# A change to a kernel

A Trainium2 kernel in Tile for eight cores. Each change is traced through the code before it is run; then its result is given, and at the end why.

## The inputs

From the reference program:

~~~python
kernel_name = 'mk_conv_preact_d1_conv_nchw256_20b66c'
_drawn_inputs = setup_float32
def setup_float32(seed: int = 0):
    np.random.seed(seed)
    _w = jnp.asarray
    def _rec_inputs():
        import jax
        import jax.numpy as jnp
        _gk = jax.random.key(0)
        x = -2.928e-05 + 0.1 * jax.random.normal(jax.random.fold_in(_gk, 1), (4, 256, 64, 64), jnp.float32)
        return x
    x = _rec_inputs()
    def _L0_conv_setup():
        import jax, jax.numpy as jnp
        import numpy as np
        B, C, H, W = (4, 256, 64, 64)
        CI = C // 2
        EPS = 1e-05
        key = jax.random.key(0)
        ks = jax.random.split(key, 3)
        return {'x': jax.random.normal(ks[0], (B, C, H, W), dtype=jnp.float32) * 0.1, 'g_w': jax.random.normal(ks[1], (CI, C), dtype=jnp.float32) * 0.05, 'g_b': jnp.zeros((CI,), dtype=jnp.float32), 'W_w': jax.random.normal(ks[2], (C, CI), dtype=jnp.float32) * 0.05, 'W_b': jnp.zeros((C,), dtype=jnp.float32), 'gamma': jnp.ones((C,), dtype=jnp.float32), 'beta': jnp.zeros((C,), dtype=jnp.float32)}
    _L0_conv_all = _L0_conv_setup()
    _L0_conv_in = {k: v for k, v in _L0_conv_all.items() if k in ('g_w', 'g_b', 'W_w', 'W_b', 'gamma', 'beta', )}
    del _L0_conv_all
    return {
        "x": x,
        "L0_conv_g_w": _L0_conv_in["g_w"],
        "L0_conv_g_b": _L0_conv_in["g_b"],
        "L0_conv_W_w": _L0_conv_in["W_w"],
        "L0_conv_W_b": _L0_conv_in["W_b"],
        "L0_conv_gamma": _L0_conv_in["gamma"],
        "L0_conv_beta": _L0_conv_in["beta"],
    }
def setup_float32(seed=0):
    import zlib
    import numpy as np
    out = dict(_drawn_inputs(seed))
    spreads = {'L0_conv_g_b': (0.0, 0.1),
     'L0_conv_W_b': (0.0, 0.1),
     'L0_conv_gamma': (1.0, 0.2),
     'L0_conv_beta': (0.0, 0.1)}
    factors = {}
    for name, (base, spread) in spreads.items():
        noise = np.random.default_rng([zlib.crc32(name.encode()), seed]).standard_normal(out[name].shape)
        drawn = base * np.exp(spread * noise) if base else spread * noise
        out[name] = jnp.asarray(drawn.astype(out[name].dtype))
    for name, factor in factors.items():
        out[name] = (out[name] * factor).astype(out[name].dtype)
    return out
def setup_inputs():
    return {k: jnp.asarray(v).astype(jnp.bfloat16) for k, v in setup_float32(0).items()}
~~~

## The kernel

This version passes the check below.

~~~python
import numpy as np
import concourse.bass as bass
from concourse import mybir
from concourse.libnrt import get_dma_mask_from_physical, logical_to_physical_core_id, PhysicalAddress
F32 = mybir.dt.float32
BF = mybir.dt.bfloat16
AF = mybir.ActivationFunctionType
ALU = mybir.AluOpType
AX = mybir.AxisListType
PS = bass.MemoryType.PSUM
POOL = mybir.EngineType.Pool
NP = 4096
NTOT = 4 * NP
S_SH, T_SH, N_MID = 46.0, -34.0, 256.0
DIRECT = {0: [0, 1, 4, 5], 1: [1, 4, 5], 2: [2, 3, 6, 7], 3: [3, 6, 7], 4: [6, 7], 5: [6, 7], 6: [], 7: []}
def input_shard_spec():
    return {}
def kernel(tc, ins, outs):
    nc = tc.nc
    x, out = ins["x"], outs[0]
    xv = x.rearrange("b (h p) y w -> p b h (y w)", p=128)
    ov = out.rearrange("b (h p) y w -> p b h (y w)", p=128)
    with tc.tile_pool(name="keep", bufs=1) as kp, tc.tile_pool(name="wk", bufs=2) as wk, \
            tc.tile_pool(name="sm", bufs=4) as sm, \
            tc.tile_pool(name="pf", bufs=2, space=PS) as pf, \
            tc.tile_pool(name="pa", bufs=4, space=PS) as pa:
        def ftile():
            return pf.tile([128, 1024], F32, name="f", tag="f")
        def atile():
            return pa.tile([128, 512], F32, name="acc", tag="acc")
        pid = nc.partition_id()
        batch = pid // 2
        half = pid % 2
        nhalf = (pid + 1) % 2
        offs = [half * 2048, half * 2048 + 1024, nhalf * 1024 + 1024, nhalf * 3072]
        xs = kp.tile([128, 2, NP], BF, name="xs")
        for g in range(4):
            for k in range(2 if g == 3 else 1):
                w = 512 if g == 3 else 1024
                nc.sync.dma_start(out=xs[:, :, g * 1024 + k * 512:g * 1024 + k * 512 + w],
                                  in_=xv[:, bass.ds(batch, 1), :, bass.ds(offs[g] + k * 512, w)])
        gwr = kp.tile([128, 256], BF, name="gwr")
        nc.sync.dma_start(out=gwr[:], in_=ins["L0_conv_g_w"][:, :])
        wwr = kp.tile([128, 2, 128], BF, name="wwr")
        nc.sync.dma_start(out=wwr[:], in_=ins["L0_conv_W_w"].rearrange("(h p) c -> p h c", p=128))
        gb2 = kp.tile([128, 2, 2], BF, name="gb2")
        nc.sync.dma_start(out=gb2[:, 0, :], in_=ins["L0_conv_gamma"].rearrange("(h p) -> p h", p=128))
        nc.sync.dma_start(out=gb2[:, 1, :], in_=ins["L0_conv_beta"].rearrange("(h p) -> p h", p=128))
        xr = kp.tile([128, 3, 2, NP], BF, name="xr")
        for b in range(2):
            for h in range(2):
                nc.sync.dma_start(out=xr[:, b, h, :], in_=xv[:, b + 1, h, :])
        cs = kp.tile([128, 2, 128], F32, name="cs")
        nc.gpsimd.memset(cs[:, 0], 0.125)
        nc.gpsimd.memset(cs[:, 1], 1.0)
        cgv = cs[:, 0].rearrange("p (j i) -> p j i", i=8)
        nc.gpsimd.affine_select(cgv, cgv, pattern=[[-8, 16], [0, 8]], compare_op=ALU.is_ge, fill=0.0, base=0, channel_multiplier=1)
        nc.gpsimd.affine_select(cgv, cgv, pattern=[[8, 16], [0, 8]], compare_op=ALU.is_ge, fill=0.0, base=7, channel_multiplier=-1)
        cg = kp.tile([128, 128], BF, name="cg")
        nc.gpsimd.tensor_copy(cg[:], cs[:, 0])
        nc.gpsimd.affine_select(cs[:, 1], cs[:, 1], pattern=[[-1, 128]], compare_op=ALU.is_equal, fill=0.0, base=0, channel_multiplier=1)
        idb = kp.tile([128, 128], BF, name="idb")
        nc.gpsimd.tensor_copy(idb[:], cs[:, 1])
        mhalf = kp.tile([128, 128], BF, name="mhalf")
        nc.gpsimd.memset(mhalf[:], -0.5)
        eps = kp.tile([128, 1], F32, name="eps")
        nc.vector.memset(eps[:], 1e-5)
        oneb = kp.tile([128, 1], BF, name="oneb")
        nc.vector.memset(oneb[:], 1.0)
        mh = kp.tile([128, 2], F32, name="mh")
        nc.vector.memset(mh[:], -0.5)
        wbias = kp.tile([128, 1], F32, name="wbias")
        nc.vector.memset(wbias[:], T_SH - N_MID / 2)
        st = kp.tile([128, 8, 6], F32, name="st")
        sa = kp.tile([128, 5], F32, name="sa")
        p1s = atile()
        for g in range(4):
            sl = slice(g * 1024, (g + 1) * 1024)
            for k in range(2):
                nc.vector.bn_stats(st[:, g * 2 + k, :], xs[:, 0, g * 1024 + k * 512:g * 1024 + (k + 1) * 512])
            for k in range(2 if g == 3 else 1):
                w = 512 if g == 3 else 1024
                junk = wk.tile([128, 1024], BF, name="junk", bufs=2)
                nc.scalar.activation(junk[:, :w], xs[:, 1, g * 1024 + k * 512:g * 1024 + k * 512 + w], AF.Square, accum_out=sa[:, g + k:g + k + 1])
            for k in range(2):
                nc.tensor.matmul(p1s[:], cg[:], xs[:, 1, g * 1024 + k * 512:g * 1024 + (k + 1) * 512],
                                 start=(g == 0 and k == 0), stop=(g == 3 and k == 1))
        s1 = kp.tile([128, 1], F32, name="s1")
        junk = wk.tile([128, 1024], BF, name="junk", bufs=2)
        nc.scalar.activation(junk[:, 0:512], p1s[:], AF.Identity, accum_out=s1[:])
        mv = kp.tile([128, 2, 2], F32, name="mv")
        nc.vector.tensor_reduce(mv[:, 1, 1:2], sa[:], axis=AX.X, op=ALU.add)
        nc.vector.bn_aggr(mv[:, 0, :], st[:].rearrange("p k s -> p (k s)"))
        msq = kp.tile([128, 1], F32, name="msq")
        nc.vector.tensor_tensor(msq[:], mv[:, 0, 0:1], mv[:, 0, 0:1], ALU.mult)
        nc.vector.tensor_tensor(mv[:, 0, 1:2], mv[:, 0, 1:2], msq[:], ALU.add)
        nc.vector.tensor_scalar(mv[:, 1, 1:2], mv[:, 1, 1:2], 1.0 / NP, None, op0=ALU.mult)
        nc.vector.memset(mv[:, 1, 0:1], 0.0)
        pg = atile()
        nc.tensor.matmul(pg[:, 0:4], cs[:, 0], mv[:].rearrange("p h s -> p (h s)"), start=True, stop=True)
        gm = kp.tile([128, 2, 2], F32, name="gm")
        nc.vector.tensor_copy(gm[:].rearrange("p h s -> p (h s)"), pg[:, :4])
        nc.vector.tensor_scalar(gm[:, 1, 0:1], s1[:], 1.0 / NP, None, op0=ALU.mult)
        ab = kp.tile([128, 2, 2], F32, name="ab")
        va = kp.tile([128, 2], F32, name="va")
        nc.vector.tensor_tensor(va[:], gm[:, :, 0], gm[:, :, 0], ALU.mult)
        nc.vector.scalar_tensor_tensor(va[:], gm[:, :, 1], 1e-5, va[:], op0=ALU.add, op1=ALU.subtract)
        nc.gpsimd.tensor_tensor(ab[:, 0, :], va[:], mh[:], ALU.pow)
        nc.vector.scalar_tensor_tensor(ab[:, 1, :], gm[:, :, 0], -1.0, ab[:, 0, :], op0=ALU.mult, op1=ALU.mult)
        aball = kp.tile([128, 8, 4], F32, name="aball")
        nc.gpsimd.memset(aball[:], 0.0)
        with tc.collective(replica_groups=[list(range(8))], shared_outs=[aball[:]], sems=1) as cc:
            cc.remote_dma_broadcast_einops(aball[:], ab[:].rearrange("p s h -> p (s h)"), remote_sem=cc.sems[0], repeat="R p f -> S p R f")
            cc.wait_inc(cc.sems[0], 16, acquire=[aball[:]], expected_ns=2000)
        gwT = kp.tile([128, 2, 128], BF, name="gwT")
        WT = kp.tile([128, 2, 128], BF, name="WT")
        for h in range(2):
            pt = atile()
            ptb = pt[:].bitcast(BF)
            nc.tensor.transpose(ptb[:, :128], gwr[:, h * 128:(h + 1) * 128], idb[:])
            nc.tensor.transpose(ptb[:, 128:256], wwr[:, h, :], idb[:])
            nc.scalar.copy(gwT[:, h, :], ptb[:, :128])
            nc.scalar.copy(WT[:, h, :], ptb[:, 128:256])
        UP = kp.tile([128, 16384], BF, name="UP")
        u = UP[:, 0:8192].rearrange("p (h n) -> p h n", h=2)
        phr = UP[:, 8192:16384].bitcast(F32)
        rb = kp.tile([128, 32], F32, name="rb")
        nn = kp.tile([128, 32], F32, name="nn")
        wcol = kp.tile([128, 32], F32, name="wcol")
        gk = kp.tile([128, 32, 132], BF, name="gk")
        def prelude(g):
            sl = slice(g * 1024, (g + 1) * 1024)
            eng = nc.vector if g % 2 == 0 else nc.gpsimd
            for h in range(2):
                eng.tensor_scalar(u[:, h, sl], xs[:, h, sl], ab[:, 0, h:h + 1], ab[:, 1, h:h + 1], op0=ALU.mult, op1=ALU.add)
            u2 = xr[:, 2, :, sl]
            for h in range(2):
                if g != 2:
                    eng.tensor_tensor(u2[:, h, :], u[:, h, sl], u[:, h, sl], ALU.mult)
                else:
                    nc.scalar.activation(u2[:, h, :], xs[:, h, sl], AF.Square, scale=ab[:, 0, h:h + 1], bias=ab[:, 1, h:h + 1])
        def norms(g):
            u2 = xr[:, 2, :, g * 1024:(g + 1) * 1024]
            pn = atile()
            for k in range(8):
                for h in range(2):
                    nc.tensor.matmul(pn[:, k:k + 1], u2[:, h, k * 128:(k + 1) * 128], oneb[:], start=(h == 0), stop=(h == 1))
            ts = slice(g * 8, (g + 1) * 8)
            nc.vector.tensor_scalar(rb[:, ts], pn[:, :8], -0.5, S_SH, op0=ALU.mult, op1=ALU.add)
            nc.vector.tensor_scalar(nn[:, ts], pn[:, :8], N_MID + 130.0, None, op0=ALU.min)
            nc.scalar.activation(wcol[:, ts], nn[:, ts], AF.Exp, bias=wbias[:], scale=0.5)
            nc.vector.tensor_copy(gk[:, ts, 128:129], wcol[:, ts].unsqueeze(2))
        def shifts(g):
            u2 = xr[:, 2, :, g * 1024:(g + 1) * 1024]
            for k in range(2):
                f = atile()
                for h in range(2):
                    nc.tensor.matmul(f[:], mhalf[:], u2[:, h, k * 512:(k + 1) * 512], start=(h == 0), stop=(h == 1))
                nc.scalar.copy(phr[:, g * 1024 + k * 512:g * 1024 + (k + 1) * 512], f[:])
        def values(g):
            for k4 in range(2):
                f = atile()
                t4 = g * 8 + k4 * 4
                for k in range(4):
                    for h in range(2):
                        nc.tensor.matmul(f[:, k * 128:(k + 1) * 128], u[:, h, (t4 + k) * 128:(t4 + k + 1) * 128], gwT[:, h, :], start=(h == 0), stop=(h == 1))
                nc.vector.tensor_tensor(gk[:, t4:t4 + 4, 0:128], f[:].rearrange("p (k c) -> p k c", k=4),
                                        wcol[:, t4:t4 + 4].unsqueeze(2).broadcast_to([128, 4, 128]), ALU.mult)
        for g in (0, 2, 1, 3):
            prelude(g)
        psend = kp.tile([128, 16, 129], F32, name="psend")
        precv = kp.tile([128, 16, 129], F32, name="precv")
        yT = kp.tile([128, 4, 512], BF, name="yT")
        ws = kp.tile([128, 2, 5, 6], F32, name="ws")
        wsall = kp.tile([128, 8, 60], F32, name="wsall")
        T = {}
        loads = [(h, k) for h in range(2) for k in range(2)]
        def qkdiag(j):
            e = wk.tile([128, 4, 512], BF, name="e", bufs=4)
            t = wk.tile([128, 16, 128], BF, name="T", bufs=9)
            keys, low = [], []
            for tt in range(2):
                f = ftile()
                for i in range(2):
                    r = tt * 2 + i
                    k0, c0 = j * 512 + r * 128, r * 128
                    fr = f[:, i * 512 + c0:(i + 1) * 512]
                    for h in range(2):
                        nc.tensor.matmul(fr, u[:, h, k0:k0 + 128], u[:, h, k0:(j + 1) * 512], start=(h == 0), stop=(h == 1))
                    fs = wk.tile([128, 512], F32, name="fs", tag="fs")
                    nc.vector.tensor_tensor(fs[:, c0:], fr, phr[:, k0:(j + 1) * 512], ALU.add)
                    nc.scalar.activation(e[:, r, c0:], fs[:, c0:], AF.Exp, bias=rb[:, j * 4 + r:j * 4 + r + 1])
                    keys.append((j * 4 + r, lambda q, r=r: e[:, r, q * 128:(q + 1) * 128], tuple(range(r, 4))))
                    if r < 3:
                        nc.sync.dma_start_transpose(out=t[:, r * 4 + r + 1:r * 4 + 4, :], in_=e[:, r, c0 + 128:])
            for c in range(1, 4):
                low.append((j * 4 + c, lambda q, c=c: t[:, q * 4 + c, :], tuple(range(c))))
            return keys, low
        def qkb(j, b):
            cj = slice(j * 512, (j + 1) * 512)
            e = wk.tile([128, 4, 512], BF, name="e", bufs=4)
            for tt in range(2):
                f = ftile()
                for i in range(2):
                    k0 = b * 512 + (tt * 2 + i) * 128
                    for h in range(2):
                        nc.tensor.matmul(f[:, i * 512:(i + 1) * 512], u[:, h, k0:k0 + 128], u[:, h, cj], start=(h == 0), stop=(h == 1))
                fs = wk.tile([128, 2, 512], F32, name="fs", tag="fs")
                nc.vector.tensor_tensor(fs[:], f[:].rearrange("p (i n) -> p i n", i=2),
                                        phr[:, cj].unsqueeze(1).broadcast_to([128, 2, 512]), ALU.add)
                for i in range(2):
                    kt = b * 4 + tt * 2 + i
                    nc.scalar.activation(e[:, tt * 2 + i, :], fs[:, i, :], AF.Exp, bias=rb[:, kt:kt + 1])
            t = wk.tile([128, 4, 4, 128], BF, name="T", bufs=9)
            nc.sync.dma_start_transpose(out=t[:].rearrange("p q c r -> p (q c) r"), in_=e[:].rearrange("p t n -> p (t n)"))
            T[(j, b)] = t
            if j > 1 and loads:
                lh, lk = loads.pop(0)
                lsl = slice(lk * 2048, (lk + 1) * 2048)
                tc.keep_in_program_order(nc.sync.dma_start(out=xr[:, 2, lh, lsl], in_=xv[:, 3, lh, lsl]))
            return [(b * 4 + t_, lambda q, e=e, t_=t_: e[:, t_, q * 128:(q + 1) * 128], (0, 1, 2, 3)) for t_ in range(4)]
        def tkeys(j, only=None):
            keys = []
            for (a, b), t in T.items():
                if b == j and only in (None, a):
                    keys += [(a * 4 + c, lambda q, t=t, c=c: t[:, q, c, :], (0, 1, 2, 3)) for c in range(4)]
            return keys
        def av(keys, acc, first, last, qs=(0, 1, 2, 3)):
            mm = [(kt, q, lhs) for kt, lhs, kq in keys for q in kq if q in qs]
            for n, (kt, q, lhs) in enumerate(mm):
                start = first and all(m[1] // 2 != q // 2 for m in mm[:n])
                stop = last and all(m[1] // 2 != q // 2 for m in mm[n + 1:])
                nc.tensor.matmul(acc[q // 2][:, (q % 2) * 256:(q % 2) * 256 + 129], lhs(q), gk[:, kt, :129], start=start, stop=stop)
        def aview(a):
            return a[:].rearrange("p (q c) -> p q c", q=2)[:, :, 0:129]
        stat_no = [0]
        def normalise(j, parts, q0=0):
            s, n = j - 4, 2 * len(parts)
            z = wk.tile([128, 4, 129], F32, name="z", bufs=1)
            for i, p in enumerate(parts):
                nc.vector.tensor_tensor(z[:, 2 * i:2 * i + 2, :], p, precv[:, s * 4 + q0 + 2 * i:s * 4 + q0 + 2 * i + 2, :], ALU.add)
            rd = sm.tile([128, 4, 1], F32, name="rd")
            nc.vector.tensor_scalar(z[:, :n, 128:129], z[:, :n, 128:129], 1e-37, None, op0=ALU.max)
            nc.vector.reciprocal(rd[:, :n], z[:, :n, 128:129])
            y = wk.tile([128, 4, 128], BF, name="y")
            if j == 4:
                nc.vector.tensor_tensor(y[:, :n], z[:, :n, 0:128], rd[:, :n].broadcast_to([128, n, 128]), ALU.mult)
            else:
                for q in range(n):
                    nc.scalar.activation(y[:, q, :], z[:, q, 0:128], AF.Copy, scale=rd[:, q, :])
            return y, rd
        def project(j, y, n=4, q0=0):
            s = j - 4
            f = ftile()
            fb = f[:, 0:512].bitcast(BF)
            for q in range(n):
                nc.tensor.transpose(fb[:, q * 128:(q + 1) * 128], y[:, q, :], idb[:])
            yt = yT[:, s, q0 * 128:(q0 + n) * 128]
            nc.vector.tensor_copy(yt, fb[:, 0:n * 128])
        def stats(j, n=4, q0=0):
            yt = yT[:, j - 4, q0 * 128:(q0 + n) * 128]
            f = ftile()
            for h in range(2):
                nc.tensor.matmul(f[:, h * 512:h * 512 + n * 128], WT[:, h, :], yt, start=True, stop=True)
            for h in range(2):
                nc.vector.bn_stats(ws[:, h, stat_no[0], :], f[:, h * 512:h * 512 + n * 128])
            stat_no[0] += 1
        def views(acc):
            return [aview(a) for a in acc]
        yall = UP[:].rearrange("p (r n) -> p r n", r=8)
        def arms():
            for arm in tc.SwitchCoreId([POOL], n=128):
                log = arm.logical
                base = log - log % 8
                def to(r):
                    me = logical_to_physical_core_id(log, 0)
                    ph = logical_to_physical_core_id(base + r, 0)
                    pa_ = PhysicalAddress.from_phys(ph)
                    mask = 0xFFFF if ph == me else get_dma_mask_from_physical(me, ph)
                    return dict(pid=pa_.pnc, routing_id=pa_.rid, dma_engine_mask=mask)
                n0 = 0
                for r in range(8):
                    a_, b_ = logical_to_physical_core_id(base + r, 0), logical_to_physical_core_id(base, 0)
                    n0 += 16 if a_ == b_ else bin(get_dma_mask_from_physical(a_, b_)).count("1")
                yield log % 8, to, n0
        PEO = mybir.EngineType.PE
        yp = kp.tile([128, 8, 129], F32, name="yp")
        def new():
            return [atile(), atile()]
        def send(j, acc):
            for i in range(2):
                nc.vector.tensor_copy(psend[:, j * 4 + 2 * i:j * 4 + 2 * i + 2, :], aview(acc[i]))
        def keep(j, acc):
            for i in range(2):
                q0 = (j - 4) * 4 + 2 * i
                nc.scalar.copy(yp[:, q0:q0 + 2, :], aview(acc[i]))
        with tc.manual_schedule(engines={PEO}):
            norms(0)
            shifts(0)
            k00, l00 = qkdiag(0)
            values(0)
            k01 = qkb(0, 1)
            norms(2)
            values(2)
            acc0 = new()
            av(k00, acc0, True, False)
            k04 = qkb(0, 4)
            av(k01, acc0, False, False)
            k05 = qkb(0, 5)
            av(k04, acc0, False, False)
            av(l00, acc0, False, False)
            k11, l11 = qkdiag(1)
            av(k05, acc0, False, True)
            send(0, acc0)
            k14 = qkb(1, 4)
            acc1 = new()
            av(k11, acc1, True, False)
            av(tkeys(1, 0), acc1, False, False)
            norms(1)
            k15 = qkb(1, 5)
            shifts(1)
            av(k14, acc1, False, False)
            av(l11, acc1, False, False)
            values(1)
            norms(3)
            shifts(2)
            k22, l22 = qkdiag(2)
            av(k15, acc1, False, True)
            send(1, acc1)
            k23 = qkb(2, 3)
            acc2 = new()
            av(k22, acc2, True, False)
            values(3)
            k26 = qkb(2, 6)
            av(k23, acc2, False, False)
            accp = new()
            av(tkeys(4, 0), accp, True, False)
            k27 = qkb(2, 7)
            av(k26, acc2, False, False)
            av(tkeys(4, 1), accp, False, True)
            keep(4, accp)
            k33, l33 = qkdiag(3)
            av(l22, acc2, False, False)
            av(k27, acc2, False, True)
            send(2, acc2)
            accp = new()
            av(tkeys(5, 0), accp, True, False)
            k36 = qkb(3, 6)
            acc3 = new()
            av(k33, acc3, True, False)
            av(tkeys(3, 2), acc3, False, False)
            k37 = qkb(3, 7)
            av(k36, acc3, False, False)
            av(l33, acc3, False, False)
            av(tkeys(5, 1), accp, False, True)
            keep(5, accp)
            av(k37, acc3, False, True)
            send(3, acc3)
        tiles = [(b, gg, h) for b in range(4) for gg in range(4) for h in range(2)]
        def res(b, gg, h):
            sl = slice(gg * 1024, (gg + 1) * 1024)
            return xs[:, h, sl] if b == 0 else xr[:, b - 1, h, sl]
        A1 = kp.tile([128, 4, 2], F32, name="A1")
        for b in range(4):
            nc.gpsimd.tensor_scalar(A1[:, b, :], aball[:, 2 * b, 0:2], 1.0, None, op0=ALU.add)
        for b, gg, h in tiles:
            nc.gpsimd.tensor_scalar(res(b, gg, h), res(b, gg, h), A1[:, b, h:h + 1], aball[:, 2 * b, 2 + h:3 + h], op0=ALU.mult, op1=ALU.add)
        tc.keep_in_program_order(nc.gpsimd.memset(wsall[:], 0.0))
        with tc.collective(replica_groups=[list(range(8))], shared_outs=[precv[:]], sems=1, alternate_barrier_sems=True) as cc:
            (r_ex,) = cc.sems
            for rank, to, n0 in arms():
                peer = rank ^ 1
                d1 = 0 if rank % 2 else 8
                cc.remote_dma(precv[:, d1:d1 + 8, :], psend[:, 0:8, :], remote_sem=r_ex, **to(peer))
                d2 = 8 if rank % 2 else 0
                cc.remote_dma(precv[:, d2:d2 + 8, :], psend[:, 8:16, :], remote_sem=r_ex, **to(peer))
                cc.wait_inc(r_ex, 32, acquire=[precv[:]], expected_ns=3500)
        for i in range(2):
            nc.gpsimd.tensor_tensor(precv[:, 4 * i:4 * i + 4, :], precv[:, 4 * i:4 * i + 4, :], yp[:, 4 * i:4 * i + 4, :], ALU.add)
        with tc.manual_schedule(engines={PEO}):
            k46 = qkb(4, 6)
            k47 = qkb(4, 7)
            acc4 = [atile(), atile()]
            av(k46, acc4, True, False)
            k56 = qkb(5, 6)
            av(k47, acc4, False, True)
            acc6 = [atile(), atile()]
            av(tkeys(6, 2), acc6, True, False)
            k57 = qkb(5, 7)
            sdum = sm.tile([128, 1], F32, name="sdum")
            nc.scalar.activation(sdum[:], k57[3][1](3)[:, 0:1], AF.Sqrt)
            av(tkeys(6, 3), acc6, False, False)
            y4, _ = normalise(4, views(acc4))
            acc5 = [atile(), atile()]
            av(k56, acc5, True, False)
            project(4, y4)
            stats(4)
            av(k57, acc5, False, True)
            av(tkeys(6, 4), acc6, False, False)
            y5, _ = normalise(5, views(acc5))
            acc7 = [atile(), atile()]
            for a in (2, 3, 4):
                av(tkeys(7, a), acc7, a == 2, False)
            project(5, y5)
            stats(5)
            av(tkeys(6, 5), acc6, False, True)
            y6, rd6 = normalise(6, views(acc6))
            av(tkeys(7, 5), acc7, False, True, qs=(0, 1))
            av(tkeys(7, 5), acc7, False, True, qs=(2, 3))
            project(6, y6)
        with tc.collective(replica_groups=[list(range(8))], shared_outs=[UP[:], wsall[:]], sems=2, alternate_barrier_sems=True) as cc:
            r_y, r_m = cc.sems
            for rank, to, n0 in arms():
                for s in range(3):
                    cc.remote_dma(yall[:, rank, s * 512:(s + 1) * 512], yT[:, s, :], remote_sem=r_y, **to(0))
            y70, _ = normalise(7, views(acc7[:1]), 0)
            y71, _ = normalise(7, views(acc7[1:]), 2)
            project(7, y70, 2, 0)
            project(7, y71, 2, 2)
            stats(6)
            stats(7, 2, 0)
            stats(7, 2, 2)
            for rank, to, n0 in arms():
                cc.remote_dma(wsall[:, rank, :], ws[:].rearrange("p h k s -> p (h k s)"), remote_sem=r_m, **to(0))
                cc.remote_dma(yall[:, rank, 1536:2048], yT[:, 3, :], remote_sem=r_y, **to(0))
                if rank == 0:
                    cc.wait_inc(r_m, n0, acquire=[wsall[:]], expected_ns=1500)
                    cc.wait_inc(r_y, 4 * n0, acquire=[UP[:]], expected_ns=1800)
        SRC = {2: (0, 0), 3: (0, 1), 1: (1, 0), 0: (1, 1)}
        KIND = "BCBABCABCBACBCAB"
        with tc.If(pid == 0):
            mw = kp.tile([128, 2, 2], F32, name="mw")
            for h in range(2):
                nc.vector.bn_aggr(mw[:, h, :], wsall[:, :, h * 30:(h + 1) * 30])
            sd = kp.tile([128, 2], F32, name="sd")
            nc.scalar.activation(sd[:], mw[:, :, 1], AF.Sqrt, bias=eps[:])
            sc = kp.tile([128, 2], F32, name="sc")
            nc.vector.reciprocal(sc[:], sd[:])
            nc.vector.tensor_tensor(sc[:], sc[:], gb2[:, 0, :], ALU.mult)
            dg = kp.tile([128, 2, 128], BF, name="dg")
            for h in range(2):
                nc.vector.tensor_scalar(dg[:, h, :], cs[:, 1], sc[:, h:h + 1], None, op0=ALU.mult)
            tb = kp.tile([128, 2], F32, name="tb")
            nc.vector.tensor_tensor(tb[:], sc[:], mw[:, :, 0], ALU.mult)
            nc.vector.tensor_tensor(tb[:], gb2[:, 1, :], tb[:], ALU.subtract)
            Ws = kp.tile([128, 2, 128], BF, name="Ws")
            p1 = atile()
            for h in range(2):
                nc.tensor.matmul(p1[:, h * 128:(h + 1) * 128], wwr[:, h, :], dg[:, h, :], start=True, stop=True)
            nc.scalar.copy(Ws[:], p1[:, 0:256].rearrange("p (h c) -> p h c", h=2))
            for n, (b, gg, h) in enumerate(tiles):
                rr, part = SRC[gg]
                sl = slice(gg * 1024, (gg + 1) * 1024)
                r = res(b, gg, h)
                o = wk.tile([128, 1024], BF, name="o", tag="T", bufs=9)
                kind = KIND[n % 16]
                if kind == "B":
                    for k in range(2):
                        k5 = slice(k * 512, (k + 1) * 512)
                        f = atile()
                        nc.tensor.matmul(f[:], Ws[:, h, :], yall[:, 2 * b + rr, part * 1024 + k * 512:part * 1024 + (k + 1) * 512], start=True, stop=True)
                        nc.vector.scalar_tensor_tensor(o[:, k5], f[:], tb[:, h:h + 1], r[:, k5], op0=ALU.add, op1=ALU.add)
                else:
                    f = ftile()
                    for k in range(2):
                        k5 = slice(k * 512, (k + 1) * 512)
                        if kind == "C":
                            nc.tensor.matmul(f[:, k5], idb[:], r[:, k5], start=True, stop=False)
                        nc.tensor.matmul(f[:, k5], Ws[:, h, :], yall[:, 2 * b + rr, part * 1024 + k * 512:part * 1024 + (k + 1) * 512],
                                         start=(kind == "A"), stop=True)
                    nc.scalar.activation(o[:], f[:], AF.Identity, bias=tb[:, h:h + 1])
                    if kind == "A":
                        nc.vector.tensor_tensor(o[:], o[:], r, ALU.add)
                nc.sync.dma_start(out=ov[:, b, h, sl], in_=o[:])
~~~

## The check

Each version is built for the chip and then run in the instruction-level simulator with its race detector on. The run must end, and the outputs must be finite and agree with the reference within bounds. A version can fail by a data race, a semaphore race, a deadlock, NaN or inf, wrong values, a read of memory that it has not written, or a refusal by the build. The simulator fills memory that was never written with NaN and refuses most reads of bytes that still belong to an earlier tile. Tile gives a tile its slot at its first write; tiles of one tag take their slots in the order in which the code first writes them, while other ready work may be reordered; a deadlock over slots is found when the kernel is built.

## Change 1, to the kernel above

~~~diff
--- before.py
+++ after.py
@@ -80,14 +80,14 @@
                 nc.vector.bn_stats(st[:, g * 2 + k, :], xs[:, 0, g * 1024 + k * 512:g * 1024 + (k + 1) * 512])
             for k in range(2 if g == 3 else 1):
                 w = 512 if g == 3 else 1024
-                junk = wk.tile([128, 1024], BF, name="junk", bufs=2)
+                junk = wk.tile([128, 1024], BF, name="junk", tag="T", bufs=9)
                 nc.scalar.activation(junk[:, :w], xs[:, 1, g * 1024 + k * 512:g * 1024 + k * 512 + w], AF.Square, accum_out=sa[:, g + k:g + k + 1])
             for k in range(2):
                 nc.tensor.matmul(p1s[:], cg[:], xs[:, 1, g * 1024 + k * 512:g * 1024 + (k + 1) * 512],
                                  start=(g == 0 and k == 0), stop=(g == 3 and k == 1))
         s1 = kp.tile([128, 1], F32, name="s1")
-        junk = wk.tile([128, 1024], BF, name="junk", bufs=2)
-        nc.scalar.activation(junk[:, 0:512], p1s[:], AF.Identity, accum_out=s1[:])
+        junk = wk.tile([128, 1024], BF, name="junk", tag="T", bufs=9)
+        nc.scalar.activation(junk[:, 0:512], p1s[:], AF.Identity, scale=1.0 / NP, accum_out=s1[:])
         mv = kp.tile([128, 2, 2], F32, name="mv")
         nc.vector.tensor_reduce(mv[:, 1, 1:2], sa[:], axis=AX.X, op=ALU.add)
         nc.vector.bn_aggr(mv[:, 0, :], st[:].rearrange("p k s -> p (k s)"))
@@ -100,7 +100,7 @@
         nc.tensor.matmul(pg[:, 0:4], cs[:, 0], mv[:].rearrange("p h s -> p (h s)"), start=True, stop=True)
         gm = kp.tile([128, 2, 2], F32, name="gm")
         nc.vector.tensor_copy(gm[:].rearrange("p h s -> p (h s)"), pg[:, :4])
-        nc.vector.tensor_scalar(gm[:, 1, 0:1], s1[:], 1.0 / NP, None, op0=ALU.mult)
+        nc.vector.tensor_copy(gm[:, 1, 0:1], s1[:])
         ab = kp.tile([128, 2, 2], F32, name="ab")
         va = kp.tile([128, 2], F32, name="va")
         nc.vector.tensor_tensor(va[:], gm[:, :, 0], gm[:, :, 0], ALU.mult)
@@ -135,7 +135,7 @@
                 eng.tensor_scalar(u[:, h, sl], xs[:, h, sl], ab[:, 0, h:h + 1], ab[:, 1, h:h + 1], op0=ALU.mult, op1=ALU.add)
             u2 = xr[:, 2, :, sl]
             for h in range(2):
-                if g != 2:
+                if g != 2 and (g, h) != (0, 1):
                     eng.tensor_tensor(u2[:, h, :], u[:, h, sl], u[:, h, sl], ALU.mult)
                 else:
                     nc.scalar.activation(u2[:, h, :], xs[:, h, sl], AF.Square, scale=ab[:, 0, h:h + 1], bias=ab[:, 1, h:h + 1])
@@ -175,28 +175,27 @@
         wsall = kp.tile([128, 8, 60], F32, name="wsall")
         T = {}
         loads = [(h, k) for h in range(2) for k in range(2)]
-        def qkdiag(j):
+        def qkdiag(j, keys, low):
             e = wk.tile([128, 4, 512], BF, name="e", bufs=4)
             t = wk.tile([128, 16, 128], BF, name="T", bufs=9)
-            keys, low = [], []
             for tt in range(2):
                 f = ftile()
+                fs = wk.tile([128, 2, 512], F32, name="fs", tag="fs")
                 for i in range(2):
                     r = tt * 2 + i
                     k0, c0 = j * 512 + r * 128, r * 128
                     fr = f[:, i * 512 + c0:(i + 1) * 512]
                     for h in range(2):
                         nc.tensor.matmul(fr, u[:, h, k0:k0 + 128], u[:, h, k0:(j + 1) * 512], start=(h == 0), stop=(h == 1))
-                    fs = wk.tile([128, 512], F32, name="fs", tag="fs")
-                    nc.vector.tensor_tensor(fs[:, c0:], fr, phr[:, k0:(j + 1) * 512], ALU.add)
-                    nc.scalar.activation(e[:, r, c0:], fs[:, c0:], AF.Exp, bias=rb[:, j * 4 + r:j * 4 + r + 1])
+                    nc.vector.tensor_tensor(fs[:, i, c0:], fr, phr[:, k0:(j + 1) * 512], ALU.add)
+                    nc.scalar.activation(e[:, r, c0:], fs[:, i, c0:], AF.Exp, bias=rb[:, j * 4 + r:j * 4 + r + 1])
                     keys.append((j * 4 + r, lambda q, r=r: e[:, r, q * 128:(q + 1) * 128], tuple(range(r, 4))))
                     if r < 3:
                         nc.sync.dma_start_transpose(out=t[:, r * 4 + r + 1:r * 4 + 4, :], in_=e[:, r, c0 + 128:])
+                yield
             for c in range(1, 4):
                 low.append((j * 4 + c, lambda q, c=c: t[:, q * 4 + c, :], tuple(range(c))))
-            return keys, low
-        def qkb(j, b):
+        def qkb(j, b, keys):
             cj = slice(j * 512, (j + 1) * 512)
             e = wk.tile([128, 4, 512], BF, name="e", bufs=4)
             for tt in range(2):
@@ -211,14 +210,28 @@
                 for i in range(2):
                     kt = b * 4 + tt * 2 + i
                     nc.scalar.activation(e[:, tt * 2 + i, :], fs[:, i, :], AF.Exp, bias=rb[:, kt:kt + 1])
+                if tt == 0:
+                    yield
             t = wk.tile([128, 4, 4, 128], BF, name="T", bufs=9)
             nc.sync.dma_start_transpose(out=t[:].rearrange("p q c r -> p (q c) r"), in_=e[:].rearrange("p t n -> p (t n)"))
             T[(j, b)] = t
+            keys += [(b * 4 + t_, lambda q, e=e, t_=t_: e[:, t_, q * 128:(q + 1) * 128], (0, 1, 2, 3)) for t_ in range(4)]
             if j > 1 and loads:
                 lh, lk = loads.pop(0)
                 lsl = slice(lk * 2048, (lk + 1) * 2048)
                 tc.keep_in_program_order(nc.sync.dma_start(out=xr[:, 2, lh, lsl], in_=xv[:, 3, lh, lsl]))
-            return [(b * 4 + t_, lambda q, e=e, t_=t_: e[:, t_, q * 128:(q + 1) * 128], (0, 1, 2, 3)) for t_ in range(4)]
+            yield
+        def mix(gen, *work):
+            mm = [w for ws_ in work for w in ws_]
+            for n in (len(mm) // 2, len(mm)):
+                next(gen)
+                while mm and n > 0:
+                    mm.pop(0)()
+                    n -= 1
+            for w in mm:
+                w()
+            for _ in gen:
+                pass
         def tkeys(j, only=None):
             keys = []
             for (a, b), t in T.items():
@@ -227,28 +240,34 @@
             return keys
         def av(keys, acc, first, last, qs=(0, 1, 2, 3)):
             mm = [(kt, q, lhs) for kt, lhs, kq in keys for q in kq if q in qs]
+            calls = []
             for n, (kt, q, lhs) in enumerate(mm):
                 start = first and all(m[1] // 2 != q // 2 for m in mm[:n])
                 stop = last and all(m[1] // 2 != q // 2 for m in mm[n + 1:])
-                nc.tensor.matmul(acc[q // 2][:, (q % 2) * 256:(q % 2) * 256 + 129], lhs(q), gk[:, kt, :129], start=start, stop=stop)
+                calls.append(lambda kt=kt, q=q, lhs=lhs, start=start, stop=stop: nc.tensor.matmul(
+                    acc[q // 2][:, (q % 2) * 256:(q % 2) * 256 + 129], lhs(q), gk[:, kt, :129], start=start, stop=stop))
+            return calls
+        def run(calls):
+            for c in calls:
+                c()
         def aview(a):
             return a[:].rearrange("p (q c) -> p q c", q=2)[:, :, 0:129]
         stat_no = [0]
         def normalise(j, parts, q0=0):
             s, n = j - 4, 2 * len(parts)
-            z = wk.tile([128, 4, 129], F32, name="z", bufs=1)
+            z = wk.tile([128, 4, 129], F32, name="z", bufs=3)
             for i, p in enumerate(parts):
                 nc.vector.tensor_tensor(z[:, 2 * i:2 * i + 2, :], p, precv[:, s * 4 + q0 + 2 * i:s * 4 + q0 + 2 * i + 2, :], ALU.add)
             rd = sm.tile([128, 4, 1], F32, name="rd")
             nc.vector.tensor_scalar(z[:, :n, 128:129], z[:, :n, 128:129], 1e-37, None, op0=ALU.max)
             nc.vector.reciprocal(rd[:, :n], z[:, :n, 128:129])
-            y = wk.tile([128, 4, 128], BF, name="y")
-            if j == 4:
+            y = wk.tile([128, 4, 128], BF, name="y", bufs=3)
+            if j == 4 or q0 == 2:
                 nc.vector.tensor_tensor(y[:, :n], z[:, :n, 0:128], rd[:, :n].broadcast_to([128, n, 128]), ALU.mult)
             else:
                 for q in range(n):
                     nc.scalar.activation(y[:, q, :], z[:, q, 0:128], AF.Copy, scale=rd[:, q, :])
-            return y, rd
+            return y
         def project(j, y, n=4, q0=0):
             s = j - 4
             f = ftile()
@@ -294,67 +313,55 @@
             for i in range(2):
                 q0 = (j - 4) * 4 + 2 * i
                 nc.scalar.copy(yp[:, q0:q0 + 2, :], aview(acc[i]))
+        K = {(j, b): [] for j in DIRECT for b in DIRECT[j]}
+        L = {j: [] for j in range(4)}
+        def blk(j, b):
+            return qkdiag(j, K[j, j], L[j]) if b == j else qkb(j, b, K[j, b])
         with tc.manual_schedule(engines={PEO}):
+            g00 = blk(0, 0)
+            next(g00)
             norms(0)
             shifts(0)
-            k00, l00 = qkdiag(0)
             values(0)
-            k01 = qkb(0, 1)
+            for _ in g00:
+                pass
+            g01 = blk(0, 1)
+            next(g01)
             norms(2)
             values(2)
+            next(g01)
             acc0 = new()
-            av(k00, acc0, True, False)
-            k04 = qkb(0, 4)
-            av(k01, acc0, False, False)
-            k05 = qkb(0, 5)
-            av(k04, acc0, False, False)
-            av(l00, acc0, False, False)
-            k11, l11 = qkdiag(1)
-            av(k05, acc0, False, True)
+            mix(blk(0, 4), av(K[0, 0], acc0, True, False))
+            mix(blk(0, 5), av(K[0, 1], acc0, False, False), av(L[0], acc0, False, False))
+            norms(1)
+            mix(blk(1, 1), av(K[0, 4], acc0, False, False))
+            shifts(1)
+            mix(blk(1, 4), av(K[0, 5], acc0, False, True))
             send(0, acc0)
-            k14 = qkb(1, 4)
             acc1 = new()
-            av(k11, acc1, True, False)
-            av(tkeys(1, 0), acc1, False, False)
-            norms(1)
-            k15 = qkb(1, 5)
-            shifts(1)
-            av(k14, acc1, False, False)
-            av(l11, acc1, False, False)
-            values(1)
+            mix(blk(1, 5), av(K[1, 1], acc1, True, False), av(tkeys(1, 0), acc1, False, False))
             norms(3)
             shifts(2)
-            k22, l22 = qkdiag(2)
-            av(k15, acc1, False, True)
+            values(1)
+            mix(blk(2, 2), av(K[1, 4], acc1, False, False), av(L[1], acc1, False, False))
+            values(3)
+            mix(blk(2, 3), av(K[1, 5], acc1, False, True))
             send(1, acc1)
-            k23 = qkb(2, 3)
             acc2 = new()
-            av(k22, acc2, True, False)
-            values(3)
-            k26 = qkb(2, 6)
-            av(k23, acc2, False, False)
             accp = new()
-            av(tkeys(4, 0), accp, True, False)
-            k27 = qkb(2, 7)
-            av(k26, acc2, False, False)
-            av(tkeys(4, 1), accp, False, True)
+            mix(blk(2, 6), av(K[2, 2], acc2, True, False), av(tkeys(4, 0), accp, True, False))
+            mix(blk(2, 7), av(K[2, 3], acc2, False, False), av(tkeys(4, 1), accp, False, True), av(L[2], acc2, False, False))
             keep(4, accp)
-            k33, l33 = qkdiag(3)
-            av(l22, acc2, False, False)
-            av(k27, acc2, False, True)
+            accp = new()
+            mix(blk(3, 3), av(tkeys(5, 0), accp, True, False), av(K[2, 6], acc2, False, False))
+            mix(blk(3, 6), av(K[2, 7], acc2, False, True), av(tkeys(5, 1), accp, False, True))
             send(2, acc2)
-            accp = new()
-            av(tkeys(5, 0), accp, True, False)
-            k36 = qkb(3, 6)
+            keep(5, accp)
             acc3 = new()
-            av(k33, acc3, True, False)
-            av(tkeys(3, 2), acc3, False, False)
-            k37 = qkb(3, 7)
-            av(k36, acc3, False, False)
-            av(l33, acc3, False, False)
-            av(tkeys(5, 1), accp, False, True)
-            keep(5, accp)
-            av(k37, acc3, False, True)
+            mix(blk(3, 7), av(K[3, 3], acc3, True, False), av(tkeys(3, 2), acc3, False, False))
+            run(av(K[3, 6], acc3, False, False))
+            run(av(L[3], acc3, False, False))
+            run(av(K[3, 7], acc3, False, True))
             send(3, acc3)
         tiles = [(b, gg, h) for b in range(4) for gg in range(4) for h in range(2)]
         def res(b, gg, h):
@@ -378,56 +385,52 @@
         for i in range(2):
             nc.gpsimd.tensor_tensor(precv[:, 4 * i:4 * i + 4, :], precv[:, 4 * i:4 * i + 4, :], yp[:, 4 * i:4 * i + 4, :], ALU.add)
         with tc.manual_schedule(engines={PEO}):
-            k46 = qkb(4, 6)
-            k47 = qkb(4, 7)
-            acc4 = [atile(), atile()]
-            av(k46, acc4, True, False)
-            k56 = qkb(5, 6)
-            av(k47, acc4, False, True)
-            acc6 = [atile(), atile()]
-            av(tkeys(6, 2), acc6, True, False)
-            k57 = qkb(5, 7)
+            acc4, acc6 = new(), new()
+            mix(blk(4, 6))
+            mix(blk(4, 7), av(tkeys(6, 2), acc6, True, False))
+            mix(blk(5, 6), av(K[4, 6], acc4, True, False), av(tkeys(6, 3), acc6, False, False))
+            mix(blk(5, 7), av(K[4, 7], acc4, False, True))
             sdum = sm.tile([128, 1], F32, name="sdum")
-            nc.scalar.activation(sdum[:], k57[3][1](3)[:, 0:1], AF.Sqrt)
-            av(tkeys(6, 3), acc6, False, False)
-            y4, _ = normalise(4, views(acc4))
-            acc5 = [atile(), atile()]
-            av(k56, acc5, True, False)
+            nc.scalar.activation(sdum[:], K[5, 7][3][1](3)[:, 0:1], AF.Sqrt)
+            y4 = normalise(4, views(acc4))
+            acc5 = new()
+            run(av(K[5, 6], acc5, True, False))
             project(4, y4)
+            run(av(K[5, 7], acc5, False, True))
             stats(4)
-            av(k57, acc5, False, True)
-            av(tkeys(6, 4), acc6, False, False)
-            y5, _ = normalise(5, views(acc5))
-            acc7 = [atile(), atile()]
-            for a in (2, 3, 4):
-                av(tkeys(7, a), acc7, a == 2, False)
+            y5 = normalise(5, views(acc5))
+            run(av(tkeys(6, 4), acc6, False, False))
+            acc7 = new()
+            run(av(tkeys(7, 2), acc7, True, False))
             project(5, y5)
+            run(av(tkeys(7, 3), acc7, False, False))
             stats(5)
-            av(tkeys(6, 5), acc6, False, True)
-            y6, rd6 = normalise(6, views(acc6))
-            av(tkeys(7, 5), acc7, False, True, qs=(0, 1))
-            av(tkeys(7, 5), acc7, False, True, qs=(2, 3))
+            run(av(tkeys(6, 5), acc6, False, True))
+            y6 = normalise(6, views(acc6))
+            run(av(tkeys(7, 4), acc7, False, False))
+            run(av(tkeys(7, 5), acc7, False, True, qs=(0, 1)))
+            y70 = normalise(7, views(acc7[:1]), 0)
+            run(av(tkeys(7, 5), acc7, False, True, qs=(2, 3)))
+            y71 = normalise(7, views(acc7[1:]), 2)
             project(6, y6)
+            project(7, y70, 2, 0)
+            stats(6)
+            project(7, y71, 2, 2)
+            stats(7, 2, 0)
+            stats(7, 2, 2)
         with tc.collective(replica_groups=[list(range(8))], shared_outs=[UP[:], wsall[:]], sems=2, alternate_barrier_sems=True) as cc:
             r_y, r_m = cc.sems
             for rank, to, n0 in arms():
                 for s in range(3):
                     cc.remote_dma(yall[:, rank, s * 512:(s + 1) * 512], yT[:, s, :], remote_sem=r_y, **to(0))
-            y70, _ = normalise(7, views(acc7[:1]), 0)
-            y71, _ = normalise(7, views(acc7[1:]), 2)
-            project(7, y70, 2, 0)
-            project(7, y71, 2, 2)
-            stats(6)
-            stats(7, 2, 0)
-            stats(7, 2, 2)
             for rank, to, n0 in arms():
+                cc.remote_dma(yall[:, rank, 1536:2048], yT[:, 3, :], remote_sem=r_y, **to(0))
                 cc.remote_dma(wsall[:, rank, :], ws[:].rearrange("p h k s -> p (h k s)"), remote_sem=r_m, **to(0))
-                cc.remote_dma(yall[:, rank, 1536:2048], yT[:, 3, :], remote_sem=r_y, **to(0))
                 if rank == 0:
                     cc.wait_inc(r_m, n0, acquire=[wsall[:]], expected_ns=1500)
                     cc.wait_inc(r_y, 4 * n0, acquire=[UP[:]], expected_ns=1800)
         SRC = {2: (0, 0), 3: (0, 1), 1: (1, 0), 0: (1, 1)}
-        KIND = "BCBABCABCBACBCAB"
+        KIND = "AACBABCBCBACBCBBBCBABCABCBACBCAB"
         with tc.If(pid == 0):
             mw = kp.tile([128, 2, 2], F32, name="mw")
             for h in range(2):
@@ -435,8 +438,7 @@
             sd = kp.tile([128, 2], F32, name="sd")
             nc.scalar.activation(sd[:], mw[:, :, 1], AF.Sqrt, bias=eps[:])
             sc = kp.tile([128, 2], F32, name="sc")
-            nc.vector.reciprocal(sc[:], sd[:])
-            nc.vector.tensor_tensor(sc[:], sc[:], gb2[:, 0, :], ALU.mult)
+            nc.vector.tensor_tensor(sc[:], gb2[:, 0, :], sd[:], ALU.divide)
             dg = kp.tile([128, 2, 128], BF, name="dg")
             for h in range(2):
                 nc.vector.tensor_scalar(dg[:, h, :], cs[:, 1], sc[:, h:h + 1], None, op0=ALU.mult)
@@ -453,7 +455,7 @@
                 sl = slice(gg * 1024, (gg + 1) * 1024)
                 r = res(b, gg, h)
                 o = wk.tile([128, 1024], BF, name="o", tag="T", bufs=9)
-                kind = KIND[n % 16]
+                kind = KIND[n]
                 if kind == "B":
                     for k in range(2):
                         k5 = slice(k * 512, (k + 1) * 512)
@@ -466,9 +468,9 @@
                         k5 = slice(k * 512, (k + 1) * 512)
                         if kind == "C":
                             nc.tensor.matmul(f[:, k5], idb[:], r[:, k5], start=True, stop=False)
-                        nc.tensor.matmul(f[:, k5], Ws[:, h, :], yall[:, 2 * b + rr, part * 1024 + k * 512:part * 1024 + (k + 1) * 512],
-                                         start=(kind == "A"), stop=True)
-                    nc.scalar.activation(o[:], f[:], AF.Identity, bias=tb[:, h:h + 1])
+                        nc.tensor.matmul(f[:, k5], (WT if kind == "A" else Ws)[:, h, :],
+                                         yall[:, 2 * b + rr, part * 1024 + k * 512:part * 1024 + (k + 1) * 512], start=(kind == "A"), stop=True)
+                    nc.scalar.activation(o[:], f[:], AF.Identity, bias=tb[:, h:h + 1], scale=sc[:, h:h + 1] if kind == "A" else 1.0)
                     if kind == "A":
                         nc.vector.tensor_tensor(o[:], o[:], r, ALU.add)
                 nc.sync.dma_start(out=ov[:, b, h, sl], in_=o[:])
~~~

### Trace

1. The diff, hunk by hunk.
   - `junk` moves to tag `"T"` (9 slots of 4096 B). The Identity pass gets `scale=1.0 / NP`, and `gm[:, 1, 0:1]` becomes a plain copy of `s1`.
   - `prelude`: (g, h) = (0, 1) squares on ScalarE.
   - `qkdiag` and `qkb` become generators that append to lists passed in. `fs` in `qkdiag` becomes one [128, 2, 512] tile per `tt`.
   - `mix`, `run` are new, and `av` returns a list of calls.
   - `z` goes from 1 to 3 buffers, `y` from 2 to 3. The `q0 == 2` part of `normalise` uses VectorE.
   - The first PE schedule is rewritten: `K`, `L`, `blk`, tags e, T, f, acc.
   - The second PE schedule is rewritten. Row 7 moves ahead of the last collective, and two remote DMAs swap places.
   - Tail: 32-letter `KIND`, `ALU.divide` for `sc`, and `WT` with `scale=sc` for kind A.

2. Statistics. Is s1/NP still the group mean? `Identity` of p1s/4096 accumulated over 512 columns gives the same sum divided by NP. The Trainium skill's ScalarE page has the affine applied before the function and the accumulator adding the results, so `tensor_copy` of `s1` is equivalent. `sa` still gets five columns from five Square passes. Closed.

3. `junk` under tag T. Six junk tiles come first, each accessed only by its own activation, so each is released afterwards. Width 2048 B fits the 4096 B slot. Closed.

4. Prelude (0, 1): Square of `scale*xs + bias` with `ab[:, 0, 1:2]` and `ab[:, 1, 1:2]` is the same value as u squared, apart from u's bf16 rounding. `u[:, 1, 0:1024]` is still written by the vector `tensor_scalar`. Closed.

5. Space, since z and y grow. The keep pool, padded to 32 B:
   - xs 16384, xr 49152, UP 32768, gk 8448, psend and precv 16512, yT 4096, yp 4128, wsall 1920, ws 256: 133664.
   - gwr, wwr, cs, cg, idb, mhalf, gwT, WT, dg, Ws: 512+512+1024+768+1024+1024 = 4864.
   - rb, nn, wcol, aball, st: 704. Seventeen small tiles at 32 B: 544.
   - Sum 139776.
   The wk pool: T 36864, e 16384, fs 8192, z 3*2080 = 6240, y 3072, sum 70752. The sm pool: 256. Total 210784, against about 208 KiB (224 KiB less 16 KiB) on the skill's SBUF page. It fits by about 2,000 B, with a growth of 1088 B over the earlier version.

6. The generators under `mix`. `qkdiag` yields twice (after each `tt`) and then fills `low`. `qkb` yields after `tt == 0` and after its keys are appended. `mix` calls `next` twice, then drains. Are the lists complete when `av` reads them? `av(K[0, 0], ...)` runs after `for _ in g00`. `L[0]` is read after that drain too. `K[0, 1]` is read after the second `next(g01)`. `K[0, 4]` is read for `blk(1, 1)`, after `mix(blk(0, 4), ...)` returned. `tkeys(4, 1)` needs T[(1, 4)], set five blocks before. Closed.

7. The first trip of the new schedule:
   `g00 = blk(0, 0)`, `next(g00)`, then `norms(0)`, `shifts(0)`.
   Up to its first `yield`, `qkdiag` with j = 0, tt = 0 issues, for i = 0 and r = 0: the two matmuls into f[:, 0:512], then
   `nc.vector.tensor_tensor(fs[:, i, c0:], fr, phr[:, k0:(j + 1) * 512], ALU.add)` with phr[:, 0:512], then
   `nc.scalar.activation(e[:, r, c0:], fs[:, i, c0:], AF.Exp, bias=rb[:, j * 4 + r:j * 4 + r + 1])` with rb[:, 0:1].
   For i = 1: phr[:, 128:512] and rb[:, 1:2].
   Who wrote those bytes? `phr` is `UP[:, 8192:16384].bitcast(F32)`, and its only writer is `nc.scalar.copy(phr[...], f[:])` in `shifts`. `rb` is written only by the `tensor_scalar` in `norms`. Both calls follow `next(g00)` in the code.

8. Could something reorder these so that the writes come first? Dependencies come from the access history in code order, so the later writes of `shifts(0)` and `norms(0)` are ordered behind the earlier reads as write-after-read. `manual_schedule` fixes only PE's order, which also has the qk matmuls ahead of `norms(0)`. Could an earlier statement have filled the bytes? UP's lower half [0, 8192) is written as `u` by `prelude`; the upper half has no earlier writer. `rb` has no memset. The earlier version called `norms(0)` and `shifts(0)` before `qkdiag(0)`. So the add reads never-written phr, and the Exp reads never-written rb.

9. Other moved reads. `next(g01)` for (0, 1) needs rb 4..7 and phr 0..511, both written by then. Block (2, 2) needs rb 8..11 and phr 1024..1535: `norms(1)` and `shifts(1)` precede. (2, 6) needs rb 24..27: `norms(3)` precedes. Only the first tile pair of `g00` is early.

10. Slots. An e tile of block n is read by PE by about block n+2 and its slot is wanted at n+4. T: at (2, 6) the live ones are (0, 4), (0, 5), (1, 4), (1, 5), diag 2, (2, 3) and itself, 7 of 9. acc: acc2 with accp fills 4 banks at `mix(blk(2, 6), ...)`, after `send(1, acc1)`. In the second part acc6 and acc4 fill four, and acc5 follows `normalise(4)`. No cycle appears.

11. Tail. `KIND` has 32 letters for 32 tiles. `WT` is unscaled, so `scale=sc` in the activation gives sc*(Wy)+tb, as `Ws` does. Statistic indices stay 0..4, all written before the `ws` DMA. Both remote DMAs keep their semaphores. Closed.

12. Weighing. Step 7 holds on every schedule, since no writer precedes the read. It is met in the first attention block, before any slot or collective question. NaN from the fill would follow from the same read, but the read of unwritten `phr` and `rb` itself comes first. The forecast is a failure as a read of memory never written.

Verdict before the run: it reads memory that it has not written, or goes out of bounds (chance of passing: 3 in 100).

### Result

The version read memory that it had not written, or went out of bounds.

~~~text
concourse.bass_interp.WorkerFailure: Worker process crashed during simulation: 1 (exit code 1), 2 (exit code 1), 3 (exit code 1), 4 (exit code 1), 5 (exit code 1), 6 (exit code 1), 7 (exit code 1), 8 (exit code 1)
Worker 1 raised RuntimeError: Attempt to read data for sbuf tensor UP_224 (id: 36) accessed memory that's uninitialized
(The other workers' errors are in this exception's `raised`, and on stderr.)
~~~

## Trying a fix

Step 7 found this fault: the message's uninitialized UP_224 is UP, whose upper half is phr, read during next(g00) before shifts(0) writes it. The early rb read has the same origin. The repair tried here runs norms(0) and shifts(0) before that first next; step 9 clears the other blocks.

~~~diff
--- before.py
+++ after.py
@@ -319,8 +319,8 @@
             return qkdiag(j, K[j, j], L[j]) if b == j else qkb(j, b, K[j, b])
         with tc.manual_schedule(engines={PEO}):
+            norms(0)
+            shifts(0)
             g00 = blk(0, 0)
             next(g00)
-            norms(0)
-            shifts(0)
             values(0)
             for _ in g00:
~~~

norms(0) fills rb columns 0 to 7 and shifts(0) fills phr columns 0 to 1023, covering blocks (0, 0), (0, 1) and (1, 1). Later reads have their writers ahead. The move adds no tile and no space: one pn and two shift tiles take acc banks before acc0 exists. The e tag stays within 4 slots and T within 9. The remaining risk is a fault in the collectives or tail that the early crash hid; it looks small. Chance of passing: 88 in 100.

The patched version stopped with an error in the simulator.

~~~text
concourse.bass_interp.WorkerFailure: Worker process crashed during simulation: 1 (exit code 1)
Worker 1 raised NotImplementedError: DVE TensorTensor wait:S[Activation_88]>=111 out=[dt.float32@sc_2596_set:[[2, 128], [1, 2]]] in=[dt.bfloat16@gb2_126_set:[[4, 128], [1, 2]], dt.float32@sd_2594_set:[[2, 128], [1, 2]]] op=AluOpType.divide  update:S[DVE_88]++1 layer=timed_kernel: divide has no VectorE implementation on trn2 (neuron-cc rejects it); use GpSimd
~~~

### A second try, on top of the first

The first fault is gone and another that it hid now shows: no worker reports UP_224, and worker 1 reaches the tail under `tc.If(pid == 0)`. The message rejects a DVE TensorTensor with bf16 gb2_126 and float32 sd_2594 as inputs, sc_2596 as output and op divide, which has no VectorE implementation on trn2. That is `nc.vector.tensor_tensor(sc[:], gb2[:, 0, :], sd[:], ALU.divide)`, which change 1 put in place of a reciprocal and a product. Only core 0 enters that branch, so only worker 1 stops. A repair has to form gamma/sd from supported operations. GpSimd is the message's suggestion, but the reciprocal and multiply pair ran in the passing version with these very tiles and dtypes. No other printed line uses divide.

~~~diff
--- before.py
+++ after.py
@@ -439,5 +439,6 @@
             nc.scalar.activation(sd[:], mw[:, :, 1], AF.Sqrt, bias=eps[:])
             sc = kp.tile([128, 2], F32, name="sc")
-            nc.vector.tensor_tensor(sc[:], gb2[:, 0, :], sd[:], ALU.divide)
+            nc.vector.reciprocal(sc[:], sd[:])
+            nc.vector.tensor_tensor(sc[:], sc[:], gb2[:, 0, :], ALU.mult)
             dg = kp.tile([128, 2, 128], BF, name="dg")
             for h in range(2):
~~~

The pair computes gamma times 1/sd into sc before dg, tb and the kind A activations read it, with operations that ran in the passing version. It adds one instruction and no tile, so the space total and slots stay as they are. What remains unproved is the code after this line: the per-partition scale with WT for kind A, the 32-letter KIND, and the final comparison and race report. By trace these hold, so a pass is likely. Chance of passing: 90 in 100.

The patched version passed the check.

The run confirms that with the reordered calls and the reciprocal-and-product pair nothing else in the version fails, though it was not run on a chip. Both faults are cured without looser checks. Given up are the head start of the first pair's matmuls over `norms(0)` and the single-instruction form of `sc`. A `yield` between those matmuls and the add in `qkdiag` is another place to mend. The other hunks passed only together.

## Why change 1 failed

Two rules decide the case. An operand's writer has to be issued before its reader, and a generator issues everything up to its first `yield` at the first `next`, VectorE and ScalarE instructions included. The first passing kernel called `norms(0)` and `shifts(0)` before `qkdiag(0)`, which protected those reads.

The second rule comes from the refusal: an ALU operation needs an implementation on the engine that issues it. The earlier kernel formed `sc` on VectorE without a division.

By the code a chip would be harmed by the early read: no shift is in place, so leftover bytes enter the Exp of block (0, 0). Not run on a chip.

The trace in hindsight. Step 7 decided it, and step 8 closed the escape by finding no earlier writer of `phr` or `rb`. Step 7 is too wide where it calls the copy in `shifts` the only writer of those bytes: the remote DMAs of the last collective also write the upper half of `UP`, through `yall`, but they come far later in the code and change nothing here. Step 12 is false where it says "before any slot or collective question": a slot deadlock is found when the kernel is built, before any read, and the `aball` collective stands earlier in the code. Recounting step 5 gives 210784 B, about 2,000 B to spare and 1088 B of growth. Step 1 listed `ALU.divide`, and step 11 closed the tail without testing whether VectorE has that operation. That was the second fault, hidden by the first; the patched version replaces the line and passes.

To carry over. When straight-line helpers become generators so that work can be interleaved, list everything issued before the first `yield`, vector and scalar instructions included, and check that each operand's writer has been called by then. Check also that each newly used ALU operation exists on the engine that issues it.
